# A change to a kernel

A Trainium2 kernel in raw Bass. Each change is traced through the code before it is run; then its result is given, and at the end why.

## The inputs

The reference program's inputs, by name, type and shape:

~~~text
L0_attn_a_x: float32 [4, 2048, 512]
L0_attn_a_Wq: float32 [512, 1024]
L0_attn_a_Wk: float32 [512, 1024]
L0_attn_a_Wv: float32 [512, 1024]
L0_attn_a_Wo: float32 [1024, 512]
L0_attn_a_bo: float32 [512]
L0_attn_b_q_w: float32 [512, 512]
L0_attn_b_k_w: float32 [512, 512]
L0_attn_b_v_w: float32 [512, 512]
L0_attn_b_Wq: float32 [16, 16, 32]
L0_attn_b_Wk: float32 [16, 16, 32]
L0_attn_b_g_w: float32 [256, 512]
L0_attn_b_g_b: float32 [256]
L0_attn_b_base_decay_logits: float32 [16, 16]
L0_attn_b_out_w: float32 [512, 512]
L0_attn_b_out_b: float32 [512]
L0_attn_b_ln_g: float32 [512]
L0_attn_b_ln_b: float32 [512]
L0_ffn_rhs: float32 [512, 512]
~~~

## The kernel

This version passes the check below. Parts that the changes do not touch are left out, as marked.

~~~python
from contextlib import ExitStack
import numpy as np
import concourse.bass as bass
from concourse import mybir
F32 = mybir.dt.float32
F16 = mybir.dt.float16
BF16 = mybir.dt.bfloat16
U32 = mybir.dt.uint32
ALU = mybir.AluOpType
ACT = mybir.ActivationFunctionType
AX_X = mybir.AxisListType.X
ABSMAX = bass.bass_isa.ReduceOp.absmax
P = 128
BATCH, SEQ, D = 4, 2048, 512
KD = D // P
T = 256
C = T // P
TILES = BATCH * SEQ // T
PER_SEQ = SEQ // T
HA, DA = 16, 64
PAIRS = HA // 2
VA = DA + 1
GROUPS = [(0, 1, 2), (3, 4, 5), (6, 7)]
INNER_A = HA * DA
KA = INNER_A // P
EPS_A = 0.001
HB, DB, R = 16, 32, 16
BB = HB * DB // P
HPB = HB // BB
MID = 64
LN_EPS = 1e-5
INT8_MAX = 127.0
MAGIC = 1.5 * 2.0 ** 23
PREPARE = ([("norm_a", c) for c in range(C)] + [("xT_a", c) for c in range(C)]
           + [("v_a", c, g) for c in range(C) for g in range(2)])
FINISH = [(n, 1, c) for c in range(C) for n in ("norm_f", "qT_f", "mm_f")]
BODY = [("norm_f", 1, 0), ("qk_a", 0), ("qk_a", 1), ("qk_a", 2), ("norm_f", 1, 1), ("qk_a", 3), ("qk_a", 4),
        ("qT_f", 1, 0), ("qk_a", 5), ("mm_f", 1, 0), ("bias_a", 0), ("qT_f", 1, 1), ("qk_a", 6), ("mm_f", 1, 1),
        ("bias_a", 1), ("kt_a", 0, 0), ("s_a", 0, 0, 0), ("s_a", 0, 0, 1), ("qk_a", 7),
        ("kt_a", 0, 1), ("s_a", 0, 1, 0), ("s_a", 0, 1, 1),
        ("o_a", 0, 0), ("s_a", 0, 2, 0), ("s_a", 0, 2, 1), ("u_a", 0, 0), ("o_a", 0, 1), ("u_a", 0, 1),
        ("o_a", 0, 2), ("u_a", 0, 2),
        ("kt_a", 1, 0), ("s_a", 1, 0, 0), ("s_a", 1, 0, 1), ("kt_a", 1, 1), ("aT_a", 0, 0), ("aT_a", 0, 1),
        ("s_a", 1, 1, 0), ("s_a", 1, 1, 1), ("norm_a", 0), ("o_a", 1, 0), ("wo_a", 0), ("norm_f", 0, 0),
        ("s_a", 1, 2, 0), ("s_a", 1, 2, 1), ("xT_a", 0), ("u_a", 1, 0), ("o_a", 1, 1), ("u_a", 1, 1),
        ("norm_a", 1), ("qT_f", 0, 0), ("o_a", 1, 2), ("mm_f", 0, 0), ("u_a", 1, 2), ("keep_a",),
        ("aT_a", 1, 0), ("v_a", 0, 0), ("aT_a", 1, 1), ("norm_b", 0), ("wo_a", 1), ("xT_b", 0), ("xT_a", 1),
        ("norm_f", 0, 1), ("v_a", 0, 1), ("v_b", 0), ("g_b", 0), ("v_a", 1, 0), ("qT_f", 0, 1), ("v_a", 1, 1),
        ("mm_f", 0, 1), ("norm_b", 1),
        ("q_b", 0), ("q_b", 1), ("k_b", 0), ("k_b", 1), ("xT_b", 1),
        ("q2_b", 0), ("q2_b", 1), ("k2_b", 0), ("qr_b", 0), ("k2_b", 1), ("qr_b", 1), ("g_b", 1), ("kr_b", 0),
        ("v_b", 1), ("kT_b", 0), ("kr_b", 1), ("s_b", 0, 0), ("s_b", 0, 1), ("s_b", 0, 2), ("s_b", 0, 3),
        ("kT_b", 1), ("y_b", 0, 0), ("y_b", 0, 1), ("u_b", 0), ("s_b", 1, 0), ("s_b", 1, 1), ("out_b", 0), ("s_b", 1, 2), ("s_b", 1, 3), ("norm_o", 0),
        ("y_b", 1, 0), ("y_b", 1, 1), ("u_b", 1), ("out_b", 1), ("norm_o", 1)]
FIRST = [s for s in BODY if s not in FINISH]
LAST = [s for s in BODY if s not in PREPARE]
NO_BANK = ("norm_a", "norm_f", "norm_b", "norm_o", "keep_a", "bias_a", "q2_b", "k2_b")
BANKS = 8
SETUP_UNITS = 25
def units(order):
    return [s for s in order if s[0] not in NO_BANK]
USES = len(units(BODY)) // BANKS
assert len(units(BODY)) % BANKS == 0
LEAD = [(PREPARE, -1, SETUP_UNITS), (FIRST, 0, SETUP_UNITS + len(units(PREPARE)))]
LOOP_UNITS = LEAD[1][2] + len(units(FIRST))
TAIL = [(LAST, TILES - 1, LOOP_UNITS + (TILES - 2) * len(units(BODY)))]
TAIL.append((FINISH, TILES, TAIL[0][2] + len(units(LAST))))
def hybrid_kernel(nc, x, Wq, Wk, Wv, Wo, bo, q_w, k_w, v_w, Wqr, Wkr, g_w, g_b, logits, out_w, out_b, ln_g, ln_b,
                  rhs, tables, out):
    ctx = ExitStack()
    with ctx:
        def sb(name, shape, dt=F32):
            return ctx.enter_context(nc.sbuf_tensor(name, shape, dt))
        def sem(name):
            return ctx.enter_context(nc.semaphore(name))
        wa = {n: (sb(f"w{n}_hi", [P, KD, INNER_A], F16), sb(f"w{n}_lo", [P, KD, INNER_A], F16)) for n in "qkv"}
        wo = (sb("wo_hi", [P, KA, D], F16), sb("wo_lo", [P, KA, D], F16))
        wb = {n: (sb(f"wb{n}_hi", [P, KD, D], F16), sb(f"wb{n}_lo", [P, KD, D], F16)) for n in "qkv"}
        wg = (sb("wg_hi", [P, KD, HB * R], F16), sb("wg_lo", [P, KD, HB * R], F16))
        wout = sb("wout", [P, KD, D])
        rhs_q = sb("rhs_q", [P, KD, D], BF16)
        rankq = sb("rankq", [P, 2, BB, P])
        rankk = sb("rankk", [P, 2, BB, HPB * R])
        scale = sb("scale", [P, 8])
        unscale = sb("unscale", [P, 8])
        SQ, SK, SV, SO, SBQ, SBK, SBV, SBG = range(8)
        eps_q = sb("eps_q", [P, 1])
        eps_k = sb("eps_k", [P, 1])
        unscale_vo = sb("unscale_vo", [P, 1])
        ident = sb("ident", [P, P])
        ident_b = sb("ident_b", [P, P], BF16)
        causal = sb("causal", [P, P])
        bo_row = sb("bo_row", [P, D])
        outb_row = sb("outb_row", [P, D])
        lng_row = sb("lng_row", [P, D])
        lnb_row = sb("lnb_row", [P, D])
        gb_row = sb("gb_row", [P, HB * R])
        rs_row = sb("rs_row", [P, D])
        q_decay = sb("q_decay", [P, BB, P])
        k_decay = sb("k_decay", [P, HB * R])
        blocks = sb("blocks", [P, P])
        decay128 = sb("decay128", [P, BB])
        eps = sb("eps", [P, 1])
        carrier = sb("carrier", [P, 1])
        zero = sb("zero", [P, 1])
        half = sb("half", [P, 1])
        xin = sb("xin", [P, C, D])
# ... lines 108 to 112 left out
        xh = sb("xh", [P, C, D])
        xaT_hi = sb("xaT_hi", [P, KD, T], F16)
        xaT_lo = sb("xaT_lo", [P, KD, T], F16)
        xT_hi = sb("xT_hi", [P, KD, T], F16)
# ... lines 117 to 129 left out
        state_b = sb("state_b", [P, BB, P])
        recip_d = sb("recip_d", [P, len(GROUPS), 6])
        region = sb("region", [P, 9248])
        def part(at, *shape):
            n = int(np.prod(shape))
            names = "abcd"[:len(shape)]
            return region[:, at:at + n].rearrange(f"p ({' '.join(names)}) -> p {' '.join(names)}",
                                                  **dict(zip(names, shape)))
        def halves(at, *shape):
            n = int(np.prod(shape)) // 2
            return region[:, at:at + n].bitcast(F16).rearrange("p (k t) -> p k t", k=shape[0])
        qk = part(0, PAIRS, 2, T)
        va = part(4096, C, HA, VA)
# ... lines 143 to 166 left out
        ps = [ctx.enter_context(nc.psum_tensor(f"bank{i}", [P, 512], F32)) for i in range(BANKS)]
        full = [sem(f"bank{i}_full") for i in range(BANKS)]
        empty = [sem(f"bank{i}_empty") for i in range(BANKS)]
        hi_done = {n: sem(f"hi_done_{n}") for n in ("xT_a", "aT_a0", "aT_a1", "xT_b")}
        stat = {n: sem(f"stats_{n}") for n in ("a", "f0", "f1", "b", "o")}
        mv = {n: sem(f"mean_var_{n}") for n in ("a", "f0", "f1", "b", "o")}
# ... lines 173 to 183 left out
        out_ready = sem("out_ready")
        rd = [sem(f"recip_d{g}") for g in range(len(GROUPS))]
        kept_a = sem("state_a_kept")
        gate_ready = sem("gate_ready")
# ... lines 188 to 217 left out
        def after_setup(eng):
            for n in ready:
                eng.wait_ge(ready[n], 1)
        class Tile:
# ... lines 222 to 239 left out
            def take(self, *step):
                u = self.taken[self.unit[step] % BANKS] = self.unit[step]
                if u >= BANKS:
                    self.eng.wait_ge(empty[u % BANKS], self.use[u // BANKS])
                return ps[u % BANKS], full[u % BANKS]
            def bank(self, *step):
                u = self.unit[step]
                return ps[u % BANKS], full[u % BANKS]
            def read(self, *step):
                u = self.unit[step]
                self.eng.wait_ge(full[u % BANKS], self.use[u // BANKS + 1])
                return ps[u % BANKS], empty[u % BANKS]
            def done(self, *step):
                u = self.unit[step]
                if self.taken.get(u % BANKS, u) > u:
                    return
                self.eng.wait_ge(empty[u % BANKS], self.use[u // BANKS + 1])
        def run(eng, steps_of):
            def walk(t, order):
                steps = steps_of(t)
                for name, *at in order:
                    if name in steps:
                        steps[name](*at)
            for order, t, base in LEAD:
                walk(Tile(eng, order, t, base), order)
            with eng.Fori(1, TILES - 1) as it:
                walk(Tile(eng, BODY, it, LOOP_UNITS, True), BODY)
            for order, t, base in TAIL:
                walk(Tile(eng, order, t, base), order)
        NAT = [("q", Wq, SQ), ("k", Wk, SK), ("v", Wv, SV), ("o", Wo, SO)]
        TRN = [("bq", q_w, SBQ), ("bk", k_w, SBK), ("bv", v_w, SBV), ("g", g_w, SBG), ("out", out_w, None)]
        parts = {"q": wa["q"], "k": wa["k"], "v": wa["v"], "o": wo, "bq": wb["q"], "bk": wb["k"], "bv": wb["v"],
                 "g": wg}
        TASKS = NAT + TRN + [("rhs", rhs, None)]
        block = ctx.enter_context(nc.Block())
        @block.sync
        def _(sp):
            for row, src in ((bo_row, bo), (outb_row, out_b), (lng_row, ln_g), (lnb_row, ln_b), (gb_row, g_b)):
                sp.dma_start(row[:, :], src.rearrange("(a n) -> a n", a=1).to_broadcast([P, src.shape[0]]))\
                    .then_inc(s_row, 16)
# ... lines 280 to 296 left out
            def load_x(t):
                sp.dma_start(xin[:, :, :], x[t].rearrange("(c p) d -> p c d", p=P)).then_inc(x_loaded, 16)
            def load_table(t):
                sp.dma_start(table[:, :], tables[t]).then_inc(table_loaded, 16)
            def store(t, counts):
                for c in range(C):
                    sp.wait_ge(out_ready, counts[c])
                    sp.dma_start(out[t][c * P:(c + 1) * P, :], ffn[:, c, :]).then_inc(out_free[c], 16)
            def next_loads(t, counts, after):
                sp.wait_ge(xhat["a"], counts[1])
                sp.wait_ge(xbias, counts[1])
                load_x(t)
                sp.wait_ge(x3_ready, counts[1])
                sp.wait_ge(b_ready, after)
                load_table(t)
# ... lines 312 to 326 left out
        def _(pool):
# ... lines 328 to 359 left out
            def steps_of(t):
                def inverse_std(n, c, counts):
                    pool.wait_ge(mv[n], counts[c])
                    pool.tensor_tensor(var_eps[:, c:c + 1], mean_var[:, c, 1:2], eps[:, :], ALU.add)\
                        .then_inc(ve[n], 1)
                    pool.wait_ge(ve[n], counts[c])
                    pool.tensor_tensor(rstd[:, c:c + 1], var_eps[:, c:c + 1], half[:, :], ALU.pow)\
                        .then_inc(rs[n], 1)
                def norm_a(c):
                    inverse_std("a", c, t.next)
                def bias_a(c):
                    if not t.first:
                        pool.wait_ge(out_ready, t.prev[c])
                    pool.wait_ge(x_loaded, t.dmas)
                    pool.tensor_tensor(xw[:, c, :], xin[:, c, :], bo_row[:, :], ALU.add).then_inc(xbias, 1)
                def keep_a():
                    t.done("u_a", 1, 2)
                    pool.wait_ge(table_loaded, t.dmas)
                    for g in range(2):
                        h = slice(g * PAIRS // 2, (g + 1) * PAIRS // 2)
                        pool.tensor_tensor(state_a[:, h, :], state_a[:, h, :],
                                           keep[:, :, None].to_broadcast([P, PAIRS // 2, 2 * VA]), ALU.mult)\
                            .then_inc(kept_a, 1)
                def norm_f(w, c):
                    inverse_std(f"f{w}", c, t.prev if w else t.chunk)
                def mm_f(w, c):
                    t.done("mm_f", w, c)
                    if w == 0:
                        pool.tensor_tensor(xw[:, c, :], xw[:, c, :], xh[:, c, :], ALU.add).then_inc(x2_ready, 1)
                    else:
                        pool.wait_ge(x3_ready, t.prev[c])
                        pool.tensor_tensor(ffn[:, c, :], xw[:, c, :], ffn[:, c, :], ALU.add).then_inc(out_ready, 1)
                def norm_b(c):
                    inverse_std("b", c, t.chunk)
                def xT_b(c):
                    t.read("xT_b", c)
                    pool.tensor_tensor(xh[:, c, :], xh[:, c, :], outb_row[:, :], ALU.add).then_inc(xh_bias, 1)
                def g_b(c):
                    pool.wait_ge(gate_ready, t.chunk[c])
                    pool.tensor_tensor(gate[:, c, :], gate[:, c, :], k_decay[:, :], ALU.mult)\
                        .then_inc(gate_k_ready, 1)
                def qr_b(i):
                    if i == 1:
                        t.read("qr_b", 1)
                        for c in range(C):
                            z = zero[:, :, None].to_broadcast([P, HB, DB - R])
                            pool.tensor_tensor(khat[:, c, :, R:DB], z, z, ALU.add).then_inc(pads_zero, 1)
                def u_b(c):
                    t.done("u_b", c)
                    pool.wait_ge(b_ready, t.chunk[c])
                    pool.tensor_tensor(state_b[:, :, :], state_b[:, :, :], u_tmp, ALU.add).then_inc(b_added, 1)
# ... lines 411 to 415 left out
                    else:
                        decay.then_inc(b_decayed, 1)
                        pool.wait_ge(b_decayed, t.tiles)
                        pool.tensor_tensor(state_b[:, :, :], state_b[:, :, :],
                                           keep[:, :, None].to_broadcast([P, BB, P]), ALU.mult)\
                            .then_inc(b_ready, 1)
                def norm_o(c):
                    inverse_std("o", c, t.chunk)
                    pool.wait_ge(xhat["o"], t.chunk[c])
                    pool.tensor_tensor(xh[:, c, :], xh[:, c, :], lng_row[:, :], ALU.mult).then_inc(lg_done, 1)
                    pool.wait_ge(lg_done, t.chunk[c])
                    pool.tensor_tensor(xh[:, c, :], xh[:, c, :], lnb_row[:, :], ALU.add).then_inc(lb_done, 1)
                    pool.wait_ge(lb_done, t.chunk[c])
                    pool.tensor_tensor(xw[:, c, :], xw[:, c, :], xh[:, c, :], ALU.add).then_inc(x3_ready, 1)
                return dict(norm_a=norm_a, bias_a=bias_a, keep_a=keep_a, norm_f=norm_f, mm_f=mm_f, norm_b=norm_b,
                            xT_b=xT_b, g_b=g_b, qr_b=qr_b, u_b=u_b, norm_o=norm_o)
            run(pool, steps_of)
        @block.tensor
        def _(pe):
            def transposes(bank, src, n, id_):
                for i in range(n):
                    last = nc.tensor.transpose(bank[:, i * P:(i + 1) * P], src(i), id_)
                return last
            unit = [0]
            def take():
                u = unit[0]
                unit[0] += 1
                if u >= BANKS:
                    pe.wait_ge(empty[u % BANKS], u // BANKS)
                return ps[u % BANKS], full[u % BANKS]
            pe.wait_ge(s_pool, 10)
            pe.wait_ge(rank_ready, 1)
            for j in range(4):
                bank, f = take()
                transposes(bank, lambda b: rank_n[:, j, b, :], BB, ident[:, :]).then_inc(f, 1)
            pe.wait_ge(kdec_ready, 1)
            bank, f = take()
            transposes(bank, lambda b: k_decay_t[:, b, :], BB, ident[:, :]).then_inc(f, 1)
            for n, (name, src, slot) in enumerate(TASKS):
                if name not in ("bq", "bk", "bv", "g", "out"):
                    continue
                pe.wait_ge(s_load[n % 2], 16 * (n // 2 + 1))
                rows = src.shape[0] // P
                st = stage[n % 2][:, 0:rows * D].rearrange("p (k n) -> p k n", k=rows)
                for k in range(KD):
                    bank, f = take()
                    transposes(bank, lambda i: st[:, i, k * P:(k + 1) * P], rows, ident[:, :]).then_inc(f, 1)
            assert unit[0] == SETUP_UNITS
            after_setup(pe)
            def three_pass(o, a, b, first, last):
                nc.tensor.matmul(o, a[0], b[0], start=first, stop=False)
                nc.tensor.matmul(o, a[0], b[1], start=False, stop=False)
                return nc.tensor.matmul(o, a[1], b[0], start=False, stop=last)
            def steps_of(t):
                def x_part(k, s, hi=xT_hi, lo=xT_lo):
                    return hi[:, k, s], lo[:, k, s]
                def xa_part(k, s):
                    return x_part(k, s, xaT_hi, xaT_lo)
                def w_part(w, k, s):
                    return w[0][:, k, s], w[1][:, k, s]
                def tok(c):
                    return slice(c * P, (c + 1) * P)
                def xT_a(c):
                    bank, f = t.take("xT_a", c)
                    pe.wait_ge(xhat["a"], t.next[c])
                    transposes(bank, lambda k: ffn[:, c, k * P:(k + 1) * P], KD, ident[:, :]).then_inc(f, 1)
                def qk_a(m):
                    bank, f = t.take("qk_a", m)
                    for j, n in enumerate("qk"):
                        for k in range(KD):
                            last = three_pass(bank[:, j * T:(j + 1) * T], w_part(wa[n], k, tok(m)),
                                              xa_part(k, slice(0, T)), k == 0, k == KD - 1)
                    last.then_inc(f, 1)
                def v_a(c, g):
                    bank, f = t.take("v_a", c, g)
                    t.done("xT_a", c)
                    for k in range(KD):
                        last = three_pass(bank[:, :], xa_part(k, tok(c)), w_part(wa["v"], k, slice(g * 512, g * 512 + 512)),
                                          k == 0, k == KD - 1)
                    last.then_inc(f, 1)
                def kt_a(c, g):
                    bank, f = t.take("kt_a", c, g)
                    if c == 0:
                        t.done("qk_a", 4 * g + 3)
                    transposes(bank, lambda i: qk[:, 4 * g + i, 1, tok(c)], 4, ident[:, :]).then_inc(f, 1)
                def s_a(c, g, p):
                    bank, f = t.take("s_a", c, g, p)
                    h = slice(64 * p, 64 * p + 64)
                    for i, m in enumerate(GROUPS[g]):
                        last = nc.tensor.matmul(bank[:, i * P:(i + 1) * P], qk[h, m, 1, tok(c)], qk[h, m, 0, tok(c)],
                                                start=True, stop=True)
                    last.then_inc(f, 1)
                def o_a(c, g):
                    bank, f = t.take("o_a", c, g)
                    if c == 0:
                        pe.wait_ge(kept_a, t.chunk[1])
                    else:
                        t.done("u_a", 0, g)
                    for p in range(2):
                        t.done("s_a", c, g, p)
                    for i, m in enumerate(GROUPS[g]):
                        at = i * 2 * VA
                        nc.tensor.matmul(bank[:, at:at + 2 * VA], qk[:, m, 0, tok(c)], state_a[:, m, :],
                                         start=True, stop=False, skip_group_check=True)
                        for p in range(2):
                            last = nc.tensor.matmul(bank[:, at + p * VA:at + (p + 1) * VA],
                                                    scores[:, 2 * (g % 2) + p, i * P:(i + 1) * P],
                                                    va[:, c, 2 * m + p, :], start=False, stop=p == 1,
                                                    skip_group_check=True)
                    last.then_inc(f, 1)
                def u_a(c, g):
                    bank, f = t.take("u_a", c, g)
                    if g == 0:
                        t.done("kt_a", c, 0)
                        t.done("kt_a", c, 1)
                    for i, m in enumerate(GROUPS[g]):
                        last = nc.tensor.matmul(bank[:, i * 2 * VA:(i + 1) * 2 * VA], ktok[:, tok(m)],
                                                va[:, c, 2 * m:2 * m + 2, :].rearrange("p h e -> p (h e)"),
                                                start=True, stop=True)
                    last.then_inc(f, 1)
                def aT_a(c, g):
                    bank, f = t.take("aT_a", c, g)
                    t.done("o_a", c, 1 if g == 0 else 2)
                    transposes(bank, lambda i: attn[:, (4 * g + i) * P:(4 * g + i + 1) * P], 4, ident[:, :])\
                        .then_inc(f, 1)
                def wo_a(c):
                    bank, f = t.take("wo_a", c)
                    for g in range(2):
                        t.done("aT_a", c, g)
                    for k in range(KA):
                        last = three_pass(bank[:, :], (aT_hi[:, k, :], aT_lo[:, k, :]), w_part(wo, k, slice(0, D)),
                                          k == 0, k == KA - 1)
                    last.then_inc(f, 1)
                def qT_f(w, c):
                    bank, f = t.take("qT_f", w, c)
                    pe.wait_ge(quantised[w], (t.prev if w else t.chunk)[c])
                    transposes(bank[:, 0:256].bitcast(BF16), lambda k: xq[:, c, k * P:(k + 1) * P], KD,
                               ident_b[:, :]).then_inc(f, 1)
                def mm_f(w, c):
                    bank, f = t.take("mm_f", w, c)
                    t.done("qT_f", w, c)
                    for k in range(KD):
                        last = nc.tensor.matmul(bank[:, :], xqT[:, k, :], rhs_q[:, k, :], start=k == 0,
                                                stop=k == KD - 1)
                    last.then_inc(f, 1)
                def xT_b(c):
                    bank, f = t.take("xT_b", c)
                    pe.wait_ge(xhat["b"], t.chunk[c])
                    transposes(bank, lambda k: xh[:, c, k * P:(k + 1) * P], KD, ident[:, :]).then_inc(f, 1)
                def qk_b(n, i, c):
                    if c == 0:
                        bank, f = t.take(f"{n}_b", i)
                    else:
                        bank, f = t.bank(f"{n}_b", i)
                    t.done("xT_b", c)
                    for j in range(2):
                        for k in range(KD):
# ... lines 573 to 575 left out
                    if c > 0:
                        last.then_inc(f, 1)
                def v_b(c):
                    bank, f = t.take("v_b", c)
                    t.done("xT_b", c)
                    for k in range(KD):
                        last = three_pass(bank[:, :], x_part(k, tok(c)), w_part(wb["v"], k, slice(0, D)),
                                          k == 0, k == KD - 1)
                    last.then_inc(f, 1)
                def g_b(c):
                    bank, f = t.take("g_b", c)
                    t.done("xT_b", c)
                    for k in range(KD):
                        last = three_pass(bank[:, 0:HB * R], x_part(k, tok(c)), w_part(wg, k, slice(0, HB * R)),
                                          k == 0, k == KD - 1)
                    last.then_inc(f, 1)
                def kr_b(c):
                    bank, f = t.take("kr_b", c)
                    for i in range(2):
                        t.done("k_b", i)
                    for b in range(BB):
                        for j in range(2):
                            last = nc.tensor.matmul(
                                bank[:, b * 64:(b + 1) * 64], rot[:, 1, j, b, tok(c)],
                                rankk[:, j, b, :],
                                start=j == 0, stop=j == 1)
                    last.then_inc(f, 1)
                def qr_b(i):
                    bank, f = t.take("qr_b", i)
                    t.done("q_b", i)
                    for b in range(2):
                        for j in range(2):
                            last = nc.tensor.matmul(bank[:, b * T:(b + 1) * T], rankq[:, j, 2 * i + b, :],
                                                    rot[:, 0, j, 2 * i + b, :], start=j == 0, stop=j == 1)
                    last.then_inc(f, 1)
                def kT_b(c):
                    bank, f = t.take("kT_b", c)
                    t.done("kr_b", c)
                    pe.wait_ge(pads_zero, t.chunk[c])
                    transposes(bank, lambda b: khat[:, c, HPB * b:HPB * b + HPB, :].rearrange("p h e -> p (h e)"),
                               BB, ident[:, :]).then_inc(f, 1)
                def s_b(c, l):
                    bank, f = t.take("s_b", c, l)
                    if l == 0:
                        t.done("kT_b", c)
                        t.done("qr_b", 0)
                        t.done("qr_b", 1)
                    h = slice(32 * l, 32 * l + 32)
                    for b in range(BB):
                        last = nc.tensor.matmul(bank[:, b * P:(b + 1) * P], khT[h, c, b, :], qh[h, b, tok(c)],
                                                start=True, stop=True)
                    last.then_inc(f, 1)
                def y_b(c, i):
                    bank, f = t.take("y_b", c, i)
                    t.done("v_b", c)
                    pe.wait_ge(b_ready, t.chunk[c])
                    for j in range(2):
                        nc.tensor.matmul(bank[:, j * P:(j + 1) * P], state_b[:, 2 * i + j, :], qh[:, 2 * i + j, tok(c)],
                                         start=j == 0, stop=False, skip_group_check=True)
                    for l in range(HPB):
                        t.done("s_b", c, l)
                        for j in range(2):
                            b = 2 * i + j
# ... lines 639 to 643 left out
                def u_b(c):
                    bank, f = t.take("u_b", c)
                    for b in range(BB):
                        last = nc.tensor.matmul(bank[:, b * P:(b + 1) * P],
                                                khat[:, c, HPB * b:HPB * b + HPB, :].rearrange("p h e -> p (h e)"),
                                                vb[:, c, b * P:(b + 1) * P], start=True, stop=True)
                    last.then_inc(f, 1)
                def out_b(c):
                    bank, f = t.take("out_b", c)
                    for i in range(2):
                        t.done("y_b", c, i)
                    for k in range(KD):
                        last = nc.tensor.matmul(bank[:, :], yT[:, c, k, :], wout[:, k, :], start=k == 0,
                                                stop=k == KD - 1)
                    last.then_inc(f, 1)
                return dict(xT_a=xT_a, qk_a=qk_a, v_a=v_a, kt_a=kt_a, s_a=s_a, o_a=o_a, u_a=u_a, aT_a=aT_a,
                             wo_a=wo_a, qT_f=qT_f, mm_f=mm_f, xT_b=xT_b, q_b=lambda i: qk_b("q", i, 0),
                             q2_b=lambda i: qk_b("q", i, 1), k_b=lambda i: qk_b("k", i, 0),
                             k2_b=lambda i: qk_b("k", i, 1), v_b=v_b, g_b=g_b, kr_b=kr_b, qr_b=qr_b, kT_b=kT_b,
                             s_b=s_b, y_b=y_b, u_b=u_b, out_b=out_b)
            run(pe, steps_of)
        @block.scalar
        def _(act):
            act.wait_ge(s_zero, 2)
            act.wait_ge(s_logit, 16 * HPB)
            nc.scalar.activation(squares_i[:, 0, :], logit[:, :], ACT.Exp, scale=-1.0).then_inc(s_exp, 1)
            u = 5
            for n, (name, src, slot) in enumerate(TASKS):
                if slot is None:
                    continue
                act.wait_ge(wscale, slot + 1)
                s = scale[:, slot:slot + 1]
                if name in ("q", "k", "v", "o"):
                    rows = src.shape[0] // P
                    st = stage[n % 2][:, 0:rows * src.shape[1]].rearrange("p (k n) -> p k n", k=rows)
                    nc.scalar.activation(parts[name][0][:, :, :], st, ACT.Copy, scale=s).then_inc(w_hi, 1)
                else:
                    n_out = src.shape[0]
                    for k in range(KD):
                        act.wait_ge(full[u % BANKS], u // BANKS + 1)
                        nc.scalar.activation(parts[name][0][:, k, :], ps[u % BANKS][:, 0:n_out], ACT.Copy, scale=s)\
                            .then_inc(w_hi, 1)
                        u += 1
            act.wait_ge(w_hi, 4 + 4 * KD)
            nc.scalar.activation(row_scale[:, 0:1], ident[:, 0:1], ACT.Copy).then_inc(ready["act"], 1)
            after_setup(act)
            def steps_of(t):
                def xT(n, c, hi):
                    bank, _ = t.read(n, c)
                    nc.scalar.activation(hi[:, :, c * P:(c + 1) * P], bank[:, :].rearrange("p (k t) -> p k t", k=KD),
                                         ACT.Copy).then_inc(hi_done[n], 1)
                def v_a(c, g):
                    bank, e = t.read("v_a", c, g)
                    nc.scalar.activation(va[:, c, 8 * g:8 * g + 8, 0:DA], bank[:, :].rearrange("p (h e) -> p h e", h=8),
                                         ACT.Copy).then_inc(e, 1)
                def kt_a(c, g):
                    bank, e = t.read("kt_a", c, g)
                    nc.scalar.activation(ktok[:, g * 512:(g + 1) * 512], bank[:, :], ACT.Copy).then_inc(e, 1)
                def aT_a(c, g):
                    bank, _ = t.read("aT_a", c, g)
                    nc.scalar.activation(aT_hi[:, 4 * g:4 * g + 4, :], bank[:, :].rearrange("p (k t) -> p k t", k=4),
                                         ACT.Copy).then_inc(hi_done[f"aT_a{g}"], 1)
                def norm_f(w, c):
                    act.wait_ge(shifted[w], (t.prev if w else t.chunk)[c])
                    nc.scalar.activation(xq[:, c, :], xh[:, c, :], ACT.Copy, bias=-MAGIC).then_inc(quantised[w], 1)
                def qT_f(w, c):
                    bank, e = t.read("qT_f", w, c)
                    nc.scalar.activation(xqT[:, :, :].rearrange("p k t -> p (k t)"), bank[:, 0:256].bitcast(BF16),
                                         ACT.Copy).then_inc(e, 1)
                def v_b(c):
                    bank, e = t.read("v_b", c)
                    nc.scalar.activation(vb[:, c, :], bank[:, :], ACT.Copy, scale=unscale[:, SBV:SBV + 1])\
                        .then_inc(e, 1)
                def g_b(c):
                    t.done("g_b", c)
                    nc.scalar.activation(gate[:, c, :], gate[:, c, :], ACT.Sigmoid).then_inc(gate_ready, 1)
                def kT_b(c):
                    bank, e = t.read("kT_b", c)
                    nc.scalar.activation(khT[:, c, :, :].rearrange("p b s -> p (b s)"), bank[:, :], ACT.Copy)\
                        .then_inc(e, 1)
                def y_b(c, i):
                    bank, e = t.read("y_b", c, i)
                    nc.scalar.activation(yT[:, c, 2 * i:2 * i + 2, :].rearrange("p k t -> p (k t)"), bank[:, 0:2 * P],
                                         ACT.Copy).then_inc(e, 1)
                return dict(xT_a=lambda c: xT("xT_a", c, xaT_hi), v_a=v_a, kt_a=kt_a, aT_a=aT_a, norm_f=norm_f, qT_f=qT_f,
                            xT_b=lambda c: xT("xT_b", c, xT_hi), v_b=v_b, g_b=g_b, kT_b=kT_b, y_b=y_b)
            run(act, steps_of)
        @block.vector
        def _(dve):
            steps_done = [0]
            def link(ins):
                steps_done[0] += 1
                ins.then_inc(s_dve, 1)
                dve.wait_ge(s_dve, steps_done[0])
            def powers_of(table, squares):
                link(nc.vector.memset(table[:, :, 0:1], 1.0))
                for n in range(7):
                    w = 1 << n
                    link(nc.vector.tensor_tensor(table[:, :, w:2 * w], table[:, :, 0:w],
                                                 squares[:, n, :, None].to_broadcast([P, BB, w]), ALU.mult))
                    link(nc.vector.tensor_tensor(squares[:, n + 1, :], squares[:, n, :], squares[:, n, :], ALU.mult))
            dve.wait_ge(s_exp, 1)
            link(nc.vector.tensor_scalar(squares_i[:, 0, :], squares_i[:, 0, :], 1.0, None, ALU.add))
            link(nc.vector.reciprocal(squares_d[:, 0, :], squares_i[:, 0, :]))
            powers_of(pow_d, squares_d)
            powers_of(pow_i, squares_i)
            nc.vector.tensor_copy(decay128[:, :], squares_d[:, 7, :])
            nc.vector.tensor_tensor(q_decay[:, :, :], pow_d, squares_i[:, 6, :, None].to_broadcast([P, BB, P]), ALU.mult)
            nc.vector.tensor_tensor(k_decay_t, pow_i, squares_d[:, 6, :, None].to_broadcast([P, BB, P]), ALU.mult)\
                .then_inc(kdec_ready, 1)
            dve.wait_ge(s_rank, 16 * 2 * HPB)
            for j in (0, 2):
                w = rank_n[:, j, :, :].rearrange("p b (i two) -> p b i two", two=2)
                turned = rank_n[:, j + 1, :, :].rearrange("p b (i two) -> p b i two", two=2)
                nc.vector.tensor_copy(turned[:, :, :, 0], w[:, :, :, 1])
                last = nc.vector.tensor_scalar(turned[:, :, :, 1], w[:, :, :, 0], -1.0, None, ALU.mult)
            last.then_inc(rank_ready, 1)
            for j in range(4):
                dve.wait_ge(full[j], 1)
                if j < 2:
                    nc.vector.tensor_copy(rankq[:, j, :, :].rearrange("p b f -> p (b f)"), ps[j][:, :]).then_inc(empty[j], 1)
                else:
                    nc.vector.tensor_copy(rankk[:, j - 2, :, :].rearrange("p b (l r) -> p (b l) r", l=HPB),
                                          ps[j][:, :].rearrange("p (h r) -> p h r", h=HB)[:, :, 0:R])\
                        .then_inc(empty[j], 1)
            dve.wait_ge(full[4], 1)
            nc.vector.tensor_copy(k_decay[:, :].rearrange("p (h r) -> p h r", h=HB),
                                  ps[4][:, :].rearrange("p (h r) -> p h r", h=HB)[:, :, 0:R]).then_inc(empty[4], 1)
            nc.vector.tensor_copy(marks[:, 15:16], squares_d[:, 0, 0:1]).then_inc(kdec_used, 1)
            u, hi = 5, 0
            for n, (name, src, slot) in enumerate(TASKS):
                dve.wait_ge(s_load[n % 2], 16 * (n // 2 + 1))
                rows = src.shape[0] // P
                width = rows * src.shape[1]
                st = stage[n % 2][:, 0:width].rearrange("p (k n) -> p k n", k=rows)
# ... lines 779 to 827 left out
            def steps_of(t):
                def heads(v, n, w):
                    return v.rearrange("p (h w) -> p h w", h=n, w=w)
                def normalise(n, c, src, dst, counts):
                    nc.vector.bn_stats(stats[:, c, :], src).then_inc(stat[n], 1)
                    dve.wait_ge(stat[n], counts[c])
                    nc.vector.tensor_copy(carrier[:, :], eps[:, :])
                    nc.vector.bn_aggr(mean_var[:, c, :], stats[:, c, :]).then_inc(mv[n], 1)
                    dve.wait_ge(mv[n], counts[c])
                    dve.wait_ge(rs[n], counts[c])
                    nc.vector.tensor_scalar(dst, src, mean_var[:, c, 0:1], rstd[:, c:c + 1], ALU.subtract, ALU.mult)\
                        .then_inc(xhat[n], 1)
                def norm_a(c):
                    if c == 0:
                        dve.wait_ge(x_loaded, t.next_dmas)
                    dve.wait_ge(out_free[c], 16 if t.first else t.dmas)
                    normalise("a", c, xin[:, c, :], ffn[:, c, :], t.next)
                def low_part(n, c, hi, lo, counts):
                    bank, e = t.read(n, c)
                    dve.wait_ge(hi_done[n], counts[c])
                    s = slice(c * P, (c + 1) * P)
                    nc.vector.tensor_tensor(lo[:, :, s], heads(bank[:, :], KD, P), hi[:, :, s], ALU.subtract)\
                        .then_inc(e, 1)
                def qk_a(m):
                    bank, e = t.read("qk_a", m)
                    nc.vector.tensor_scalar(qk[:, m, 0, :], bank[:, 0:T], 0.0, eps_q[:, :], ALU.max, ALU.add)
                    nc.vector.tensor_scalar(qk[:, m, 1, :], bank[:, T:2 * T], 0.0, eps_k[:, :], ALU.max, ALU.add)\
                        .then_inc(e, 1)
                def s_a(c, g, p):
                    bank, e = t.read("s_a", c, g, p)
                    n = len(GROUPS[g])
                    nc.vector.tensor_tensor(heads(scores[:, 2 * (g % 2) + p, 0:n * P], n, P),
                                            heads(bank[:, 0:n * P], n, P),
                                            causal[:, None, :].to_broadcast([P, n, P]), ALU.mult).then_inc(e, 1)
                def o_a(c, g):
                    bank, e = t.read("o_a", c, g)
                    n = 2 * len(GROUPS[g])
                    o = heads(bank[:, 0:n * VA], n, VA)
                    nc.vector.reciprocal(recip_d[:, g, 0:n], o[:, :, DA]).then_inc(rd[g], 1)
                    dve.wait_ge(rd[g], t.chunk[c])
                    at = 2 * GROUPS[g][0] * DA
                    nc.vector.tensor_tensor(heads(attn[:, at:at + n * DA], n, DA), o[:, :, 0:DA],
                                            recip_d[:, g, 0:n, None].to_broadcast([P, n, DA]), ALU.mult).then_inc(e, 1)
                def u_a(c, g):
                    bank, e = t.read("u_a", c, g)
                    if c == 0:
                        dve.wait_ge(kept_a, t.chunk[1])
                    else:
                        t.done("u_a", 0, g)
                    n = len(GROUPS[g])
                    m = slice(GROUPS[g][0], GROUPS[g][0] + n)
                    u = heads(bank[:, 0:n * 2 * VA], n, 2 * VA)
                    for p in range(2):
                        h, w = slice(64 * p, 64 * p + 64), slice(p * VA, (p + 1) * VA)
                        last = nc.vector.tensor_tensor(state_a[h, m, w], u[h, :, w], state_a[h, m, w], ALU.add)
                    last.then_inc(e, 1)
                def aT_a(c, g):
                    bank, e = t.read("aT_a", c, g)
                    dve.wait_ge(hi_done[f"aT_a{g}"], t.chunk[c])
                    k = slice(4 * g, 4 * g + 4)
                    nc.vector.tensor_tensor(aT_lo[:, k, :], heads(bank[:, :], 4, P), aT_hi[:, k, :], ALU.subtract)\
                        .then_inc(e, 1)
                def wo_a(c):
                    bank, e = t.read("wo_a", c)
                    dve.wait_ge(xbias, t.chunk[c])
                    nc.vector.scalar_tensor_tensor(xw[:, c, :], bank[:, :], unscale_vo[:, :], xw[:, c, :],
                                                   ALU.mult, ALU.add).then_inc(e, 1)
                def norm_f(w, c):
                    counts = t.prev if w else t.chunk
                    if w == 0:
                        t.done("wo_a", c)
                    else:
                        dve.wait_ge(x3_ready, counts[c])
                    n, at = f"f{w}", slice(c, c + 1)
                    normalise(n, c, xw[:, c, :], xh[:, c, :], counts)
                    dve.wait_ge(xhat[n], counts[c])
                    nc.vector.tensor_reduce(amax[:, at], xh[:, c, :], AX_X, ALU.max, apply_absolute_value=True)\
                        .then_inc(am[w], 1)
                    dve.wait_ge(am[w], counts[c])
                    nc.vector.tensor_scalar(row_scale[:, at], amax[:, at], 1e-12, 1.0 / INT8_MAX, ALU.max, ALU.mult)\
                        .then_inc(rsc[w], 1)
                    dve.wait_ge(rsc[w], counts[c])
                    nc.vector.reciprocal(inv_scale[:, at], row_scale[:, at]).then_inc(isc[w], 1)
                    dve.wait_ge(isc[w], counts[c])
                    nc.vector.tensor_scalar(xh[:, c, :], xh[:, c, :], inv_scale[:, at], MAGIC, ALU.mult, ALU.add)\
                        .then_inc(shifted[w], 1)
                def mm_f(w, c):
                    bank, e = t.read("mm_f", w, c)
                    to = ffn if w else xh
                    if t.final:
                        dve.wait_ge(out_free[c], 16 * TILES)
                    nc.vector.scalar_tensor_tensor(to[:, c, :], bank[:, :], row_scale[:, c:c + 1], rs_row[:, :],
                                                   ALU.mult, ALU.mult).then_inc(e, 1)
                def norm_b(c):
                    dve.wait_ge(x2_ready, t.chunk[c])
                    normalise("b", c, xw[:, c, :], xh[:, c, :], t.chunk)
                def qk_b(n, i):
                    bank, e = t.read(f"{n}_b", i)
                    if n == "q" and i == 0:
                        dve.wait_ge(table_loaded, t.dmas)
                    b = slice(2 * i, 2 * i + 2)
                    for j, turn in enumerate((cos, sin)):
                        last = nc.vector.tensor_tensor(rot[:, "qk".index(n), j, b, :], heads(bank[:, :], 2, T),
                                                       turn[:, None, :].to_broadcast([P, 2, T]), ALU.mult)
                    last.then_inc(e, 1)
                def g_b(c):
                    bank, e = t.read("g_b", c)
                    nc.vector.scalar_tensor_tensor(gate[:, c, :], bank[:, 0:HB * R], unscale[:, SBG:SBG + 1],
                                                   gb_row[:, :], ALU.mult, ALU.add).then_inc(e, 1)
                def kr_b(c):
                    bank, e = t.read("kr_b", c)
                    dve.wait_ge(gate_k_ready, t.chunk[c])
                    nc.vector.tensor_tensor(khat[:, c, :, 0:R], heads(bank[:, 0:HB * R], HB, R),
                                            heads(gate[:, c, :], HB, R), ALU.mult).then_inc(e, 1)
                def qr_b(i):
                    bank, e = t.read("qr_b", i)
                    b = slice(2 * i, 2 * i + 2)
                    nc.vector.tensor_tensor(qh[:, b, :].rearrange("p b (c t) -> p b c t", c=C),
                                            bank[:, :].rearrange("p (b c t) -> p b c t", b=2, c=C),
                                            q_decay[:, b, None, :].to_broadcast([P, 2, C, P]), ALU.mult)\
                        .then_inc(e, 1)
                def s_b(c, l):
                    bank, e = t.read("s_b", c, l)
                    if c > 0 and l == 0:
                        t.read("y_b", c - 1, 1)
                    nc.vector.tensor_tensor(heads(scores[:, l, :], BB, P), heads(bank[:, :], BB, P),
                                            causal[:, None, :].to_broadcast([P, BB, P]), ALU.mult).then_inc(e, 1)
                def u_b(c):
                    bank, e = t.read("u_b", c)
                    nc.vector.tensor_tensor(u_tmp, heads(bank[:, :], BB, P),
                                            blocks[:, None, :].to_broadcast([P, BB, P]), ALU.mult).then_inc(e, 1)
                def out_b(c):
                    bank, e = t.read("out_b", c)
                    dve.wait_ge(xh_bias, t.chunk[c])
                    nc.vector.tensor_tensor(xh[:, c, :], bank[:, :], xh[:, c, :], ALU.add).then_inc(e, 1)
                def norm_o(c):
                    t.done("out_b", c)
                    normalise("o", c, xh[:, c, :], xh[:, c, :], t.chunk)
                return dict(norm_a=norm_a, xT_a=lambda c: low_part("xT_a", c, xaT_hi, xaT_lo, t.next), qk_a=qk_a, s_a=s_a, o_a=o_a, u_a=u_a,
                             aT_a=aT_a, wo_a=wo_a, norm_f=norm_f, mm_f=mm_f, norm_b=norm_b,
                             xT_b=lambda c: low_part("xT_b", c, xT_hi, xT_lo, t.chunk), q2_b=lambda i: qk_b("q", i),
                             k2_b=lambda i: qk_b("k", i), g_b=g_b, kr_b=kr_b, qr_b=qr_b, s_b=s_b, u_b=u_b,
                             out_b=out_b, norm_o=norm_o)
            run(dve, steps_of)
def rope_tables():
# ... lines 973 to 979 left out
    for t in range(TILES):
        tables[t, :, 0:T] = cos[:, t % PER_SEQ]
        tables[t, :, T:2 * T] = sin[:, t % PER_SEQ]
        if t % PER_SEQ == PER_SEQ - 1:
            tables[t, :, 2 * T] = 0.0
    return tables
_INS = ["L0_attn_a_x", "L0_attn_a_Wq", "L0_attn_a_Wk", "L0_attn_a_Wv", "L0_attn_a_Wo", "L0_attn_a_bo",
        "L0_attn_b_q_w", "L0_attn_b_k_w", "L0_attn_b_v_w", "L0_attn_b_Wq", "L0_attn_b_Wk", "L0_attn_b_g_w",
        "L0_attn_b_g_b", "L0_attn_b_base_decay_logits", "L0_attn_b_out_w", "L0_attn_b_out_b", "L0_attn_b_ln_g",
        "L0_attn_b_ln_b", "L0_ffn_rhs"]
def kernel(**inputs):
# ... lines 991 to 994 left out
    for name in _INS:
# ... lines 996 to 999 left out
        args.append(nc.dram_tensor(f"in_{name}", a.shape, mybir.dt.from_np(a.dtype), kind="ExternalInput").ap())
    arrays["in_tables"] = rope_tables()
    args.append(nc.dram_tensor("in_tables", arrays["in_tables"].shape, F32, kind="ExternalInput").ap())
    out = nc.dram_tensor("out_0", (TILES, T, D), F32, kind="ExternalOutput").ap()
    hybrid_kernel(nc, *args, out)
    r = run_bass_kernel_spmd(nc, [arrays], core_ids=[0])
    return r.results[0]["out_0"].reshape(BATCH, SEQ, D)
~~~

## The check

Each version is built for the chip and then run in the instruction-level simulator with its race detector on. The run must end, and the outputs must be finite and agree with the reference within bounds. A version can fail by a data race, a semaphore race, a deadlock, NaN or inf, wrong values, a read of memory that it has not written, or a refusal by the build. The simulator fills memory that was never written with NaN and refuses most reads of bytes that still belong to an earlier tile. The race detector takes semaphore waits and drains, with what follows from them, as order. Queue order serves between TensorE's matmuls and transposes, except in the row-tile case below; on another engine it does not order a compute instruction's write after an earlier compute instruction's read, whatever the distance. It also counts as data races, when nothing orders them, two engines on one PSUM bank and 32-partition quadrant, reads included; two matmuls from different row tiles of one tiling mode into one bank and quadrant; and two Pool instructions in which different Q7 cores both read or both write the same 16 partitions, the cores being counted from each operand's start partition. A wait on an engine's compute instruction covers its earlier compute instructions. Most reads of SBUF or PSUM bytes last written under another tensor's name are refused, padding included.

## Change 1, to the kernel above

~~~diff
--- before.py
+++ after.py
@@ -33,19 +33,20 @@
 MAGIC = 1.5 * 2.0 ** 23
 PREPARE = ([("norm_a", c) for c in range(C)] + [("xT_a", c) for c in range(C)]
            + [("v_a", c, g) for c in range(C) for g in range(2)])
-FINISH = [(n, 1, c) for c in range(C) for n in ("norm_f", "qT_f", "mm_f")]
-BODY = [("norm_f", 1, 0), ("qk_a", 0), ("qk_a", 1), ("qk_a", 2), ("norm_f", 1, 1), ("qk_a", 3), ("qk_a", 4),
-        ("qT_f", 1, 0), ("qk_a", 5), ("mm_f", 1, 0), ("bias_a", 0), ("qT_f", 1, 1), ("qk_a", 6), ("mm_f", 1, 1),
+FINISH = [(n, 1, c) for c in range(C) for n in ("norm_f", "round_f", "qT_f", "mm_f")]
+BODY = [("norm_f", 1, 0), ("qk_a", 0), ("qk_a", 1), ("qk_a", 2), ("norm_f", 1, 1), ("round_f", 1, 0), ("qk_a", 3),
+        ("qT_f", 1, 0), ("qk_a", 4), ("mm_f", 1, 0), ("bias_a", 0), ("round_f", 1, 1), ("qk_a", 5), ("qT_f", 1, 1), ("qk_a", 6),
+        ("mm_f", 1, 1),
         ("bias_a", 1), ("kt_a", 0, 0), ("s_a", 0, 0, 0), ("s_a", 0, 0, 1), ("qk_a", 7),
-        ("kt_a", 0, 1), ("s_a", 0, 1, 0), ("s_a", 0, 1, 1),
+        ("s_a", 0, 1, 0), ("s_a", 0, 1, 1), ("kt_a", 0, 1),
         ("o_a", 0, 0), ("s_a", 0, 2, 0), ("s_a", 0, 2, 1), ("u_a", 0, 0), ("o_a", 0, 1), ("u_a", 0, 1),
         ("o_a", 0, 2), ("u_a", 0, 2),
         ("kt_a", 1, 0), ("s_a", 1, 0, 0), ("s_a", 1, 0, 1), ("kt_a", 1, 1), ("aT_a", 0, 0), ("aT_a", 0, 1),
-        ("s_a", 1, 1, 0), ("s_a", 1, 1, 1), ("norm_a", 0), ("o_a", 1, 0), ("wo_a", 0), ("norm_f", 0, 0),
-        ("s_a", 1, 2, 0), ("s_a", 1, 2, 1), ("xT_a", 0), ("u_a", 1, 0), ("o_a", 1, 1), ("u_a", 1, 1),
-        ("norm_a", 1), ("qT_f", 0, 0), ("o_a", 1, 2), ("mm_f", 0, 0), ("u_a", 1, 2), ("keep_a",),
-        ("aT_a", 1, 0), ("v_a", 0, 0), ("aT_a", 1, 1), ("norm_b", 0), ("wo_a", 1), ("xT_b", 0), ("xT_a", 1),
-        ("norm_f", 0, 1), ("v_a", 0, 1), ("v_b", 0), ("g_b", 0), ("v_a", 1, 0), ("qT_f", 0, 1), ("v_a", 1, 1),
+        ("s_a", 1, 1, 0), ("s_a", 1, 1, 1), ("norm_a", 0), ("o_a", 1, 0), ("wo_a", 0), ("norm_f", 0, 0), ("round_f", 0, 0),
+        ("s_a", 1, 2, 0), ("s_a", 1, 2, 1), ("xT_a", 0), ("o_a", 1, 1), ("u_a", 1, 0), ("u_a", 1, 1),
+        ("norm_a", 1), ("o_a", 1, 2), ("u_a", 1, 2), ("keep_a",), ("qT_f", 0, 0),
+        ("aT_a", 1, 0), ("v_a", 0, 0), ("mm_f", 0, 0), ("aT_a", 1, 1), ("v_a", 0, 1), ("norm_b", 0), ("wo_a", 1), ("xT_b", 0), ("xT_a", 1),
+        ("norm_f", 0, 1), ("round_f", 0, 1), ("v_b", 0), ("g_b", 0), ("v_a", 1, 0), ("qT_f", 0, 1), ("v_a", 1, 1),
         ("mm_f", 0, 1), ("norm_b", 1),
         ("q_b", 0), ("q_b", 1), ("k_b", 0), ("k_b", 1), ("xT_b", 1),
         ("q2_b", 0), ("q2_b", 1), ("k2_b", 0), ("qr_b", 0), ("k2_b", 1), ("qr_b", 1), ("g_b", 1), ("kr_b", 0),
@@ -54,7 +55,7 @@
         ("y_b", 1, 0), ("y_b", 1, 1), ("u_b", 1), ("out_b", 1), ("norm_o", 1)]
 FIRST = [s for s in BODY if s not in FINISH]
 LAST = [s for s in BODY if s not in PREPARE]
-NO_BANK = ("norm_a", "norm_f", "norm_b", "norm_o", "keep_a", "bias_a", "q2_b", "k2_b")
+NO_BANK = ("norm_a", "norm_f", "round_f", "norm_b", "norm_o", "keep_a", "bias_a", "q2_b", "k2_b")
 BANKS = 8
 SETUP_UNITS = 25
 def units(order):
@@ -703,7 +704,7 @@
                     bank, _ = t.read("aT_a", c, g)
                     nc.scalar.activation(aT_hi[:, 4 * g:4 * g + 4, :], bank[:, :].rearrange("p (k t) -> p k t", k=4),
                                          ACT.Copy).then_inc(hi_done[f"aT_a{g}"], 1)
-                def norm_f(w, c):
+                def round_f(w, c):
                     act.wait_ge(shifted[w], (t.prev if w else t.chunk)[c])
                     nc.scalar.activation(xq[:, c, :], xh[:, c, :], ACT.Copy, bias=-MAGIC).then_inc(quantised[w], 1)
                 def qT_f(w, c):
@@ -725,7 +726,7 @@
                     bank, e = t.read("y_b", c, i)
                     nc.scalar.activation(yT[:, c, 2 * i:2 * i + 2, :].rearrange("p k t -> p (k t)"), bank[:, 0:2 * P],
                                          ACT.Copy).then_inc(e, 1)
-                return dict(xT_a=lambda c: xT("xT_a", c, xaT_hi), v_a=v_a, kt_a=kt_a, aT_a=aT_a, norm_f=norm_f, qT_f=qT_f,
+                return dict(xT_a=lambda c: xT("xT_a", c, xaT_hi), v_a=v_a, kt_a=kt_a, aT_a=aT_a, round_f=round_f, qT_f=qT_f,
                             xT_b=lambda c: xT("xT_b", c, xT_hi), v_b=v_b, g_b=g_b, kT_b=kT_b, y_b=y_b)
             run(act, steps_of)
         @block.vector
~~~

### Trace

1. The hunks, in order.
- `FINISH` and the head of `BODY`: `round_f` is a new step. The order of `qk_a` 3 to 6, `qT_f` 1 and `mm_f` 1 changes, and `kt_a 0 1` moves behind `s_a 0 1 0` and `s_a 0 1 1`. Touched: unit numbers and so banks, `full`/`empty`, `qk`, `ktok`, `scores`, `xq`, `xqT`.
- Middle of `BODY`: `round_f 0 c` is added, `o_a 1 1` comes before `u_a 1 0`, `qT_f 0 0` and `mm_f 0 0` move later, `v_a 0 1` moves earlier.
- `NO_BANK` gains `round_f`.
- ScalarE: `norm_f` is renamed `round_f`, body unchanged, and the dict is updated.

2. Are the unit totals kept? Every moved bank step occurs once: `qk_a` 0 to 7, both `kt_a 0`, `qT_f`, `mm_f`, `o_a 1`, `u_a 1` and all four `v_a`. `round_f` is in `NO_BANK`, so `len(units(BODY)) % BANKS == 0` holds as before. `SETUP_UNITS` is untouched.

3. Is any new name left out of a list? `FINISH` now holds `("round_f", 1, c)`, so `FIRST` drops the w=1 rounds and the final part runs them. Pool, TensorE and VectorE dicts lack `round_f`, and `if name in steps` skips it. They keep their `norm_f` entries, and ScalarE no longer has one. ScalarE waits `shifted[w]` with the same counts, and VectorE issues that increment in `norm_f`, which stands earlier in the list each time. No cycle arises: `norm_f(1,1)` on VectorE precedes `round_f 1 0` and needs only `x3_ready`, the Pool's `rs` and its own links.

4. Can `xqT` be overwritten while it is read? ScalarE's `qT_f(1,1)` waits the `full` of its transposes. Those stand after `mm_f(1,0)` on TensorE, whose matmuls complete in program order. For w=0 the order is `qT_f 0 0`, `mm_f 0 0`, `qT_f 0 1`. `mm_f` itself has `t.done("qT_f", w, c)`. The order holds.

5. Does moving `kt_a 0 1` lose a wait? The lines are:
`if c == 0: t.done("qk_a", 4 * g + 3)` in `kt_a`. With g=0 this waits for `qk_a 3`, and with g=1 for `qk_a 7`.
`s_a` holds only `t.take("s_a", c, g, p)` before it reads `qk[h, m, 1, tok(c)]` and `qk[h, m, 0, tok(c)]`. For g=1, `GROUPS[1]` is (3, 4, 5).
Before the change, `kt_a 0 1` preceded `s_a 0 1 0`, so `qk_a 7` had been waited for. Now the only wait in between is whatever `take` provides, namely the `empty` of the unit eight earlier.

6. The middle trips, with units relative to the start of `BODY`: qk0 0, qk1 1, qk2 2, qk3 3, qT_f(1,0) 4, qk4 5, mm_f(1,0) 6, qk5 7, qT_f(1,1) 8, qk6 9, mm_f(1,1) 10, kt_a(0,0) 11, s_a(0,0,0) 12, s_a(0,0,1) 13, qk7 14, s_a(0,1,0) 15, s_a(0,1,1) 16, kt_a(0,1) 17. `s_a(0,1,0)` takes the bank of unit 7, which is `qk_a 5`. VectorE's last write to `qk[:, 5]` carries that `empty`, and a wait on it covers the engine's earlier instructions, slot 4 included. In the loop and in `LAST`, which keeps the FINISH steps, the read is ordered.

7. The first tile walks `FIRST`, without `qT_f 1` and `mm_f 1`. The relative units become: qk0 to qk6 at 0 to 6, kt_a(0,0) 7, s_a(0,0,0) 8, s_a(0,0,1) 9, qk7 10, s_a(0,1,0) 11, s_a(0,1,1) 12, kt_a(0,1) 13. The base is 25 + 6 = 31, which shifts the banks but not the distance of eight. `s_a(0,1,0)` is unit 42, bank 2. It waits for the `empty` of unit 34, which is `qk_a 3`. It then reads `qk[0:64, 4]` and `qk[0:64, 5]`, written by VectorE in units 35 and 36.

8. Does another TensorE wait cover them? The takes of units 0 to 6 wait on setup or `PREPARE` units. `kt_a(0,0)` waits `qk_a 3`. `s_a(0,0,0)`, `s_a(0,0,1)` and `qk_a 7` take the banks of qk0, qk1 and qk2. `qk_a` has no other wait. The Pool's `bias_a` and ScalarE's `kt_a` feed nothing that TensorE waits on here. So nothing orders VectorE's `nc.vector.tensor_scalar(qk[:, m, 0, :], ...)` and its `qk[:, m, 1, :]` partner for m = 4 and 5 before these matmuls. `s_a(0,1,1)` waits only `qk_a 4`, so its read of slot 5 is bare too. The two engines are independent processors, as the Trainium skill's architecture page states, so the queue positions give no order.

9. Could the `done` shortcut matter here? `self.taken.get(u % BANKS, u) > u` returns only when TensorE has already taken the bank again, and that take waited for the same release. In `kt_a(0,1)` the wait for `qk_a 7` is real, but it now comes after both `s_a` steps.

10. The remaining moves. `u_a 1 0` behind `o_a 1 1`: `o_a(1,1)` reads state group 1, `u_a(1,0)` adds into group 0, and `u_a(1,1)` still follows `o_a(1,1)`. `scores` slots 0 and 1 are rewritten by `s_a(1,2,*)` after `o_a(1,0)`, as the `full` wait shows. `v_a(0,1)` writes `va[:, 0]`, whose last reader, `u_a(0,2)`, is earlier on TensorE, and its source `xaT` chunk 0 is covered by `t.done("xT_a", 0)`. `mm_f(0,0)` overwrites `xh` after `round_f(0,0)` through `quantised`, the `qT_f` transposes and the `full` of `mm_f`. All of these close.

11. Weighing. The uncovered read of `qk` slots 4 and 5 in the first tile is missing an order on every schedule, since it follows from the semaphore values alone. Stale bytes or wrong numbers would be a consequence that depends on timing, while the race detector looks for exactly this missing order. No deadlock or build refusal shows up in the printed lines. The forecast is a data race between VectorE's `qk_a 4`/`qk_a 5` writes and TensorE's `s_a(0,1,0)` in `FIRST`.

Verdict before the run: it fails with a data race (chance of passing: 4 in 100).

### Result

The version failed with a data race.

~~~text
RaceCondition: Single-core race (core 0)
READ(region) without proper synchronization with prior op WRITE(region) which is DVE instruction #144, but this READ is only synchronized with DVE instructions through #143.
Prior Instruction I-4288 : DVE TensorScalarPtr wait:S[bank3_full]>=5 out=[dt.float32@region_set+2048:[[9248, 128], [1, 256]]] in=[dt.float32@bank3_set:[[512, 128], [1, 256]], 0, dt.float32@eps_q_set:[[1, 128], [1, 1]]] op0=AluOpType.max reverse0=False op1=AluOpType.add reverse1=False apply_transpose=False is_tensor_scalar_addr=False is_scalar_tensor_tensor=False is_tensor_tensor_scan=False negate_second_output=False 
Current Instruction I-937 :  PE Matmult out=[dt.float32@bank2_set+128:[[512, 128], [1, 128]]] in=[dt.float32@region_set+2048:[[9248, 64], [1, 128]], dt.float32@region_set+2304:[[9248, 64], [1, 128]]] start_tensor_calc=True stop_tensor_calc=True tile_size=(64, 128) tile_position=(0, 0) 
~~~

## Trying a fix

Step 8 found this fault. `bank3_full>=5` marks VectorE's write for `qk_a 4`; `region_set+2048` is slot 4. The PE read into `bank2_set+128` is `s_a(0,1,0)` at m = 4. `s_a` needs its own wait through its group's last slot, keeping `kt_a 0 1` late.

~~~diff
--- before.py
+++ after.py
@@ -502,4 +502,6 @@
                 def s_a(c, g, p):
                     bank, f = t.take("s_a", c, g, p)
+                    if c == 0 and p == 0:
+                        t.done("qk_a", GROUPS[g][-1])
                     h = slice(64 * p, 64 * p + 64)
                     for i, m in enumerate(GROUPS[g]):
~~~

In `FIRST`, `s_a(0,1,0)` now waits for the `empty` of `qk_a 5`, unit 36 on bank 4, which covers slots 4 and 5 and also serves `s_a(0,1,1)`. VectorE's `qk_a` steps stand earlier and need nothing from these scores, so no cycle arises. In the middle trips `done` returns where the bank was retaken. No count changes. The remaining risk is a fault in another reordered step or in left-out lines that the first race hid. Chance of passing: 88 in 100.

The patched version passed the check.

The pass confirms that the new `t.done` supplies the missing order, and it shows no second fault; the patched version was not run on a chip. The patch cures the fault. It gives up the freedom of `s_a(0,1,0)` in `FIRST` to start before `qk_a 5` is released. For groups 0 and 2, `kt_a` already waits far enough. Moving `kt_a 0 1` back would also mend it, but would take back part of the reorder.

## Why change 1 failed

The rule is the checker's: a TensorE read of what VectorE wrote needs a semaphore wait that covers the write. The Trainium skill's architecture page agrees that engines synchronize only through semaphores, so a chip could read stale `qk` bytes; that outcome was not run. Before the change, the wait for `qk_a 7` in `kt_a 0 1` stood ahead of these matmuls and covered the earlier VectorE writes.

The trace in hindsight. One sentence in step 3 is false: it says that the Pool, TensorE and VectorE dicts keep their `norm_f` entries, but TensorE's dict never had one, and `if name in steps` skips `norm_f` there. Nothing in the verdict rests on it. Steps 5, 7 and 8 decided the case, and they hold. Step 6 rightly found the loop body ordered. The unit numbers in steps 6 and 7 and the waits drawn from them rest on `self.unit` and `self.use`, which are likely filled in the left-out lines of `Tile`; the message agrees with them for the first tile. The message names only slot 4; slot 5, and the bare read in `s_a(0,1,1)`, follow from the same code. The patched version covers both: the wait at p = 0 also serves p = 1, which comes later on TensorE.

To carry over. When a step is moved past another in an order list, list the waits it made on behalf of later steps, and recheck each reader's bank-reuse wait in every variant of the list. A shortened first-tile list can reuse the bank of an earlier step than the loop body does.
